# A change to a kernel

A Trainium2 kernel in raw Bass. Each change is traced through the code before it is run; then its result is given, and at the end why.

## The inputs

The reference program's inputs, by name, type and shape:

~~~text
x: float32 [6250, 64]
src: int32 [200000]
dst: int32 [200000]
edge_attr_64: float32 [200000, 64]
edge_weight1: float32 [200000, 1]
L0_gnn_Wa: float32 [64, 64]
L0_gnn_att_w: float32 [128, 1]
L0_gnn_Wg: float32 [64, 64]
L0_gnn_gate_w: float32 [192, 1]
L1_gnn_eng: float32 [64]
L1_gnn_enb: float32 [64]
L1_gnn_eW1: float32 [64, 256]
L1_gnn_eb1: float32 [256]
L1_gnn_eW2: float32 [256, 64]
L1_gnn_eb2: float32 [64]
L1_gnn_Wq: float32 [3, 64, 64]
L1_gnn_bq: float32 [3, 64]
L1_gnn_Wkn: float32 [3, 64, 64]
L1_gnn_bkn: float32 [3, 64]
L1_gnn_Wke: float32 [3, 64, 64]
L1_gnn_bke: float32 [3, 64]
L1_gnn_Wvn: float32 [3, 64, 64]
L1_gnn_bvn: float32 [3, 64]
L1_gnn_Wve: float32 [3, 64, 64]
L1_gnn_bve: float32 [3, 64]
L1_gnn_Wself: float32 [3, 64, 64]
L1_gnn_bself: float32 [3, 64]
L1_gnn_Wih: float32 [3, 64, 64]
L1_gnn_bih: float32 [3, 64]
L1_gnn_Whh: float32 [3, 64, 64]
L1_gnn_bhh: float32 [3, 64]
L1_gnn_Wout: float32 [3, 64, 64]
L1_gnn_bout: float32 [3, 64]
L1_gnn_n1g: float32 [3, 64]
L1_gnn_n1b: float32 [3, 64]
L1_gnn_n2g: float32 [3, 64]
L1_gnn_n2b: float32 [3, 64]
L1_gnn_mW1: float32 [3, 64, 256]
L1_gnn_mb1: float32 [3, 256]
L1_gnn_mW2: float32 [3, 256, 64]
L1_gnn_mb2: float32 [3, 64]
L1_gnn_ng: float32 [64]
L1_gnn_nb: float32 [64]
~~~

## The kernel

This version passes the check below. Parts that the changes do not touch are left out, as marked.

~~~python
import concourse.bass as bass
from concourse import mybir
from contextlib import ExitStack
P = 128
N = 6250
E = 200000
D = 64
H = 8
HD = D // H
L = 3
HID = 4 * D
C = 56
NCH = 28
T = C * NCH
EP = P * T
NT = 49
NPR = (NT + 1) // 2
NP = 2 * NPR * P
# ... lines 19 to 23 left out
NB = len(BLK)
PAIRS = C // 2
PT = C // 8
BIG = 1e30
R0 = 3 + 2 * D
# ... lines 29 to 34 stand in the diff
NTW, NLW = 19, 30
A_DVE = 3 * NB
B_PE, B_ACT, B_DVE = 11, 8, 5
HALVES = (range(0, 3), range(3, NB))
# ... lines 39 to 43 left out
def build(nc, A, out):
    f32, bf16, i32 = mybir.dt.float32, mybir.dt.bfloat16, mybir.dt.int32
    ALU, ACT, AX = mybir.AluOpType, mybir.ActivationFunctionType, mybir.AxisListType
# ... lines 47 to 54 left out
    qexp = dram("qexp", (EP + NP, D))
    st0 = dram("st0", (EP + 1 + P, R0))
    st1 = dram("st1", (EP + 1 + P, R1))
# ... lines 58 to 62 left out
    def chunk_rows(t, width, c):
        return t[0:EP, :].rearrange("(p t) w -> p (t w)", p=P)[:, bass.ds(c * (C * width), C * width)]
    src_pt = A["src"].rearrange("(p t) -> p t", p=P)
    ew_pt = A["edge_weight1"].rearrange("(p t) o -> p (t o)", p=P)
    with ctx:
        def sbx(stack):
            return lambda name, shape, dt=f32: stack.enter_context(nc.sbuf_tensor(name, shape, dt))
        def sem(name):
            return ctx.enter_context(nc.semaphore(name))
        sb = sbx(ctx)
        ident = sb("ident", [P, P])
        onesD = sb("onesD", [P, P])
        cont = sb("cont", [P, T])
        srcI = sb("srcI", [P, 2, C], i32)
        firstI = sb("firstI", [P, 1], i32)
        endI = sb("endI", [P, NT], i32)
        startI = sb("startI", [P, NT], i32)
        fixI = sb("fixI", [P, 1], i32)
# ... lines 81 to 86 stand in the diff
        MX = sb("MX", [P, V1])
        MXT = sb("MXT", [V1, P])
        MT = sb("MT", [V1, P])
        VT = sb("VT", [V1, P])
        sh = sb("sh", [V1, 2, P])
# ... lines 92 to 94 left out
        wide = sb("wide", [P, 2, V1])
        rfix = sb("rfix", [P, R0])
        wfix = sb("wfix", [P, R0])
        Wkvp = sb("Wkvp", [P, 4 * D])
# ... lines 99 to 107 left out
        PS = ctx.enter_context(nc.psum_tensor("PS", [P, 8, 512], f32))
# ... lines 109 to 118 left out
        waits_sp, waits_pool, waits_pe = sem("waits_sp"), sem("waits_pool"), sem("waits_pe")
# ... lines 120 to 133 left out
        st0_out = [sem(f"st0_out{u}") for u in range(2)]
# ... lines 135 to 139 left out
        u_x, u_dve, u_act, u_pe, u_out = (sem(n) for n in ("u_x", "u_dve", "u_act", "u_pe", "u_out"))
        l_w = sem("l_w")
        l_t = sem("l_t")
        a_x, a_pe, a_dve, a_act, h_out = (sem(n) for n in ("a_x", "a_pe", "a_dve", "a_act", "h_out"))
# ... lines 144 to 150 stand in the diff
        done1 = sem("done1")
        kv_ready = sem("kv_ready")
# ... lines 153 to 159 stand in the diff
        first = ExitStack()
        sb = sbx(first)
        Wcat = sb("Wcat", [D, 132])
        Wa_s = sb("Wa_s", [D, D])
# ... lines 164 to 198 left out
        OHW = NT + P
# ... lines 200 to 235 left out
        rows0 = G0f[:, 0:NT * R0].rearrange("p (t w) -> p t w", t=NT)
# ... lines 237 to 239 left out
        tq0 = S0f[:, (2 * NPR + NT) * D:(2 * NPR + 2 * NT) * D].rearrange("p (t d) -> p t d", t=NT)
        n49 = [S0f[:, 2 * (NPR + NT) * D + NT * k:2 * (NPR + NT) * D + NT * (k + 1)] for k in range(8)]
        xT0 = G0f[:, NT * R0:NT * R0 + NW]
        first.close()
# ... lines 244 to 271 stand in the diff
        block = ctx.enter_context(nc.Block())
        @block.sync
        def _(sp):
            loads = ((dstI[:, :], A["dst"].rearrange("(p t) -> p t", p=P)),
# ... lines 276 to 278 left out
                     (gw2r[:, :], A["gate_w"][D:2 * D, :].rearrange("d o -> o d").broadcast_to([P, D])),
                     (W1raw[0:D, :], A["eW1"]), (W1raw[D:P, :], A["eW1"]),
                     (engc[0:D, :], A["eng"].unsqueeze(1)), (engc[D:P, :], A["eng"].unsqueeze(1)),
                     (enbc[:, :], A["enb"].unsqueeze(1)),
# ... lines 283 to 288 left out
            def load_features(g):
                sp.dma_start(xg[:, :, :], A["x"][bass.ds(g * GN, GN), :].rearrange("(t p) d -> p t d", p=P)).then_inc(n0_x, 16)
            load_features(0)
            def col(l, j, name, s):
                for q in range(2):
                    sp.dma_start(cb[q * D:(q + 1) * D, j:j + 1], A[name][bass.ds(l, 1), :].rearrange("o d -> d o"),
                                 allow_slow_non_contiguous=True).then_inc(s, 16)
            def mat(l, dst, name, s, rows=slice(0, D)):
                sp.dma_start(dst, A[name][bass.ds(l, 1), rows, :].rearrange("o a b -> (o a) b")).then_inc(s, 16)
            def table_weights(l):
                for j, name in ((N1G, "n1g"), (N1B, "n1b")):
                    col(l, j, name, l_t)
                for q in range(2):
# ... lines 302 to 309 stand in the diff
            sp.dma_start(s2exp[0:EP, :].rearrange("(p k t) o -> p k (t o)", p=P, k=4),
# ... lines 311 to 319 stand in the diff
            def store_tables(g):
                sp.wait_ge(n0_act, 4 * g + 4)
                sp.dma_start(tab0[bass.ds(g * GN, GN), :].rearrange("(t p) w -> p t w", p=P), tg[:, :, 0:W0]).then_inc(n0_tab, 16)
            with sp.Fori(0, NG - 1) as g:
# ... lines 324 to 327 left out
                sp.sem_inc(n0_free, 1)
# ... lines 329 to 337 left out
            def loads(c, u, index):
                if index:
                    sp.wait_ge(seen0, c + 1)
                    sp.dma_start(srcI[:, u, :], src_pt[:, bass.ds(c * C, C)]).then_inc(idx0[u], 16)
                sp.wait_ge(xe_free, c + 1)
                sp.dma_start(xe[:, u, :, :].rearrange("p c d -> p (c d)"), chunk_rows(A["edge_attr_64"], D, c)).then_inc(xe_in[u], 16)
                sp.wait_ge(done0, c + 1)
                sp.dma_start(ewC[:, u, :], ew_pt[:, bass.ds(c * C, C)]).then_inc(in0[u], 16)
                sp.dma_start(s2C[:, u, :], chunk_rows(s2exp, 1, c)).then_inc(in0[u], 16)
                sp.dma_start(chunk_rows(qexp, D, c).rearrange("p (k n) -> p k n", k=8),
                             zeros[:, :].unsqueeze(1).broadcast_to([P, 8, C * D // 8])).then_inc(zq, 16)
# ... lines 349 to 354 left out
            for u in range(2):
                sp.wait_ge(st0_out[u], 16 * (NCH // 2 + 1))
# ... lines 357 to 360 left out
            sp.wait_ge(zq, 16 * NCH)
            sp.wait_ge(ea_out, 16 * (NCH + 1))
            sp.dma_start(nX, x1Td[:, :]).then_inc(a_x, 16)
            sp.wait_ge(a_x, 16)
            with sp.Fori(0, L) as l:
# ... lines 366 to 368 left out
                for q in range(2):
                    rows = slice(q * D, (q + 1) * D)
# ... lines 371 to 379 left out
                for k in range(NB):
                    hold(sp, waits_sp, a_dve, l * A_DVE + 2 * NB + k + 1)
# ... lines 382 to 386 left out
                hold(sp, waits_sp, q_put, (l + 1) * (16 * NT))
                hold(sp, waits_sp, q_first, (l + 1) * 16)
                sp.dma_start(qexp[0:EP, :].rearrange("(p t) d -> p t d", p=P)[:, 0, :], qb[:, :]).then_inc(q_done, 16)
                hold(sp, waits_sp, q_done, (l + 1) * 16)
                hold(sp, waits_sp, h_out, (l + 1) * 32)
                for k in range(2):
                    hold(sp, waits_sp, a_out[k], (l + 1) * (16 * ((NB + 1 - k) // 2)))
                with sp.Fori(0, NCH // 2) as i:
                    for u in range(2):
# ... lines 396 to 405 stand in the diff
                table_weights(l + 1)
                hold(sp, waits_sp, b_dve, (l + 1) * (B_DVE * NB) + 1)
            for q in range(2):
                for j, name in ((NGC, "ng"), (NBC, "nb")):
                    sp.dma_start(cb[q * D:(q + 1) * D, j:j + 1], A[name].unsqueeze(1), allow_slow_non_contiguous=True).then_inc(c_x, 16)
# ... lines 411 to 418 left out
        def _(pool):
# ... lines 420 to 425 left out
            for first, w in ((0, NT), (NT, P)):
                last = nc.gpsimd.iota(rep[:, first * C:(first + w) * C].rearrange("p (w c) -> p w c", c=C),
                                      [[1, w], [0, C]], base=0, channel_multiplier=0, **exact)
            last.then_inc(pool_c, 1)
# ... lines 430 to 443 left out
            nc.gpsimd.indirect_dma_start(out=rfix[:, 0:W0], out_offset=None, in_=tab0[:, :],
                                         in_offset=IND(ap=firstI[:, 0:1], axis=0)).then_inc(s2_first, 16)
            pool.wait_ge(p_dve, 6)
            pool.wait_ge(idx0[1], 16)
            gathers(1, G0, tab0, lambda t: got0[1])
            with pool.Fori(1, NCH // 2) as i:
                for u in range(2):
# ... lines 451 to 459 stand in the diff
                nc.gpsimd.indirect_dma_start(out=st[:, :], out_offset=IND(ap=fixI[:, 0:1], axis=0),
                                             in_=wfix[:, 0:R], in_offset=None).then_inc(f_put, 16)
                hold(pool, waits_pool, f_put, o * 16 + 16)
# ... lines 463 to 469 stand in the diff
                        hold(pool, waits_pool, a_dve, l * A_DVE + 2 * NB + j // 8 + 1)
                    nc.gpsimd.indirect_dma_start(out=qexp[:, :], out_offset=IND(ap=startI[:, j:j + 1], axis=0),
                                                 in_=q_all[:, j, :], in_offset=None).then_inc(q_put, 16)
                hold(pool, waits_pool, q_dram, l * 16 + 16)
                nc.gpsimd.indirect_dma_start(out=qb[:, :], out_offset=None, in_=tabq[:, :],
                                             in_offset=IND(ap=firstI[:, 0:1], axis=0)).then_inc(q_first, 16)
                for k in range(2):
                    hold(pool, waits_pool, a_out[k], (l + 1) * (16 * ((NB + 1 - k) // 2)))
                hold(pool, waits_pool, h_out, (l + 1) * 32)
                with pool.Fori(0, NCH // 2) as i:
                    for u in range(2):
                        c = 2 * i + u
# ... lines 482 to 488 stand in the diff
            pe.wait_ge(w_in, 16 * NWIN)
            pe.wait_ge(p_dve, 2)
            tr(PS[0:D, 6, 0:D], Wa_s[:, :], ident[0:D, 0:D])
            mm(PS[:, 7, 0:1], W1raw[0:D, 0:P], enbc[:, :], start=True, stop=True)
            mm(PS[:, 7, 1:2], W1raw[0:D, P:2 * P], enbc[:, :], start=True, stop=True).then_inc(p_pe, 1)
            pe.wait_ge(p_dve, 4)
            mm(PS[0:D, 6, 64:66], WaT[:, :], attc[:, :], start=True, stop=True).then_inc(p_pe, 1)
            pe.wait_ge(p_dve, 5)
            zb = zw[:, :].bitcast(bf16)
            mm(PS[0:NT, 7, 0:P], zb[:, 0:NT], zb[:, 0:P], start=True, stop=False, skip_group_check=True)
            def degrees(c, u):
                pe.wait_ge(oh_ready, 2 * c + 2)
                for t in range(C):
                    last = mm(PS[0:NT, 7, 0:P], oh[u][:, t, 0:NT], oh[u][:, t, NT:OHW], start=False, stop=False,
                              skip_group_check=True)
                last.then_inc(oh_used, 1)
            pe.sem_inc(n0_free, 1)
            with pe.Fori(0, NG) as g:
                hold(pe, waits_pe, n0_x, 16 * g + 16)
                for j in range(TG):
                    last = tr(PSf[0:D, 2048 + j * P:2048 + (j + 1) * P], xg[:, j, :], ident[:, :])
                last.then_inc(n0_pe, 1)
                degrees(2 * g, 0)
                pe.wait_ge(n0_act, 4 * g + 1)
                for j in range(TG):
                    last = mm(PSf[:, j * 256:j * 256 + 132], xTg[0:D, j * P:(j + 1) * P], Wcat[:, :], start=True, stop=True)
                last.then_inc(n0_pe, 1)
# ... lines 516 to 519 left out
            mm(PS[0:NT, 7, 0:P], zb[:, 0:NT], zb[:, 0:P], start=False, stop=True, skip_group_check=True).then_inc(p_pe, 1)
            pe.wait_ge(n0_act, 4 * NG)
            pe.wait_ge(p_dve, 6)
            mm(PS[0:NT, 1, 0:1], tri[0:NT, 0:NT], cumR[0:NT, P - 1:P], start=True, stop=True).then_inc(p_pe, 1)
# ... lines 524 to 527 left out
            tr(PS[0:V1, 5, 0:P], F2b[:, :], ident[:, :]).then_inc(p_pe, 1)
            pe.wait_ge(p_dve, PD_END)
            def turn(u, s):
                for j in range(4):
                    t = 8 * s + 2 * j
                    last = tr(PS[:, 0, j * P:(j + 1) * P], xe[:, u, t:t + 2, :].rearrange("p a d -> p (a d)"), ident[:, :])
                last.then_inc(m_pe, 1)
            with pe.Fori(0, NCH // 2) as i:
                for u in range(2):
# ... lines 537 to 539 left out
                    for s in range(PT):
                        pe.wait_ge(m_act, 42 * c + (1 if s == 0 else 6 * s))
                        for r in range(2):
                            for kh in range(2):
                                last = mm(PS[:, 1 + 2 * r + kh, :], W1p[:, r, kh, :], xT8[:, :], start=True, stop=True)
                            last.then_inc(m_pe, 1)
                        if s < PT - 1:
                            turn(u, s + 1)
                        for r in range(2):
                            pe.wait_ge(m_act, 42 * c + 6 * s + 3 + 2 * r)
                            for kh in range(2):
                                last = mm(PS[:, 5, :], W2p[:, kh, r, :], hid8[:, r, kh, :],
                                          start=(r == 0 and kh == 0), stop=(r == 1 and kh == 1))
                        last.then_inc(m_pe, 1)
            def fix(V, o, maxes, fm):
                pe.wait_ge(f_dve, o * 5 + 1)
                if fm is not None:
                    tr(PS[0:D, 2, 0:P], fm, ident[:, :])
                tr(PS[0:V, 0, 0:P], MX[:, 0:V], ident[:, :])
                tr(PS[0:V, 1, 0:P], maxes, ident[:, :]).then_inc(f_pe, 1)
                pe.wait_ge(f_dve, o * 5 + 3)
                if fm is not None:
                    tr(PS[:, 5, 0:D], FMT[:, 1, :], ident[0:D, 0:D])
                tr(PS[:, 3, 0:V], sh[0:V, 0, :], ident[0:V, 0:V])
                tr(PS[:, 4, 0:V], sh[0:V, 1, :], ident[0:V, 0:V]).then_inc(f_pe, 1)
            fix(V0, 0, S0[:, 1, C, 1:1 + V0], S0[:, 1, C, 1 + V0:R0])
            for k in range(NB):
                c0, w = BLK[k]
                pe.wait_ge(u_dve, NB + 2 + k)
                for j in range(w // P):
                    m = c0 // P + j
                    last = tr(PS[:, k, j * P:(j + 1) * P], xn0p[:, m * P:(m + 1) * P], ident[:, :])
                last.then_inc(u_pe, 1)
            def per_block(step, done, sem_, base, first):
                for k in range(NB):
                    hold(pe, waits_pe, sem_, base + first + k + 1)
# ... lines 576 to 579 left out
            with pe.Fori(0, L) as l:
                hold(pe, waits_pe, l_t, (l + 1) * (16 * NTW))
                hold(pe, waits_pe, b_dve, l * (B_DVE * NB) + 1)
# ... lines 583 to 585 left out
                for k in range(NB):
                    c0, w = BLK[k]
                    hold(pe, waits_pe, a_dve, l * A_DVE + NB + k + 1)
                    if k == 0:
                        hold(pe, waits_pe, a_act, (l + 1) * (2 * NB))
                    if k >= 2:
                        hold(pe, waits_pe, a_dve, l * A_DVE + 2 * NB + k - 1)
                    for j in range(w // P):
                        last = mm(PS[:, 4 * (k % 2) + j, 0:6 * D], nH[:, c0 + j * P:c0 + (j + 1) * P], Wqkv[:, :], start=True, stop=True)
                    last.then_inc(a_pe, 1)
                with pe.Fori(0, NCH // 2) as i:
                    for u in range(2):
                        n = l * NCH + 2 * i + u
                        pe.wait_ge(ea_in[u], l * (NCH // 2 * 16) + i * 16 + 16)
                        for s in range(PT):
# ... lines 601 to 618 stand in the diff
                    for j in range(w // P):
                        last = tr(PS[:, k, j * P:(j + 1) * P], nag[:, c0 + j * P:c0 + (j + 1) * P], ident[:, :])
                    return last
                def gates(k, c0, w):
                    mm(PS[:, k, 0:w], Wn[:, 1, :], nB2[:, c0:c0 + w], start=True, stop=False)
                    return mm(PS[:, k, 0:w], Wn[:, 2, :], nH[:, c0:c0 + w], start=False, stop=True)
                def product(i, src):
                    return lambda k, c0, w: mm(PS[:, k, 0:w], Wn[:, i, :], src[:, c0:c0 + w], start=True, stop=True)
                def hidden(kh, q):
                    return lambda k, c0, w: mm(PS[:, k, 0:w], mW1s[:, q, kh * P:(kh + 1) * P], nB5[:, c0:c0 + w], start=True, stop=True)
                def folded(k, c0, w):
                    for n, src in enumerate(HIDDEN):
                        last = mm(PS[:, k, 0:w], mW2s[:, n // 2, n % 2, :], src[:, c0:c0 + w], start=(n == 0), stop=(n == 3))
                    return last
                A_ = l * (B_ACT * NB)
                def on(half, step, sem_, base, steps, awaited):
                    for k in half:
                        hold(pe, waits_pe, sem_, base + after(steps, awaited, k))
                        step(k, *BLK[k]).then_inc(b_pe, 1)
                for half in HALVES:
                    for k in half:
                        hold(pe, waits_pe, sums_ready, l * NB + k + 1)
                        turned(k, *BLK[k]).then_inc(b_pe, 1)
                    if half is HALVES[0]:
                        hold(pe, waits_pe, b_x, l * 32 + 32)
# ... lines 644 to 655 left out
            def tail(step, sem_, first):
                for k in range(NB):
                    pe.wait_ge(sem_, first + k + 1)
                    step(k, *BLK[k]).then_inc(c_pe, 1)
            def back(k, c0, w):
                for j in range(w // P):
                    last = tr(PS[:, k, j * P:(j + 1) * P], nB5[:, c0 + j * P:c0 + (j + 1) * P], ident[:, :])
# ... lines 663 to 668 left out
        def _(act):
            f = nc.scalar.activation
            with act.Fori(0, NG) as g:
                act.wait_ge(n0_pe, 2 * g + 1)
                f(xTg[0:D, :], PSf[0:D, 2048:2048 + GN], ACT.Copy).then_inc(n0_act, 1)
# ... lines 674 to 676 left out
                f(tg[:, :, :], w[:, 0:TG, 0:132], ACT.Copy).then_inc(n0_act, 1)
                f(s2n[:, bass.ds(g * TG, TG)], w[:, 0:TG, 130], ACT.Copy).then_inc(n0_act, 1)
                f(xg1[:, bass.ds(g * TG, TG)], w[:, 0:TG, 131], ACT.Copy).then_inc(n0_act, 1)
# ... lines 680 to 693 left out
            def edges(c, u, ahead):
                features(c, 1)
                for s in range(PT):
# ... lines 697 to 706 left out
                    act.wait_ge(m_pe, 28 * c + (4 * s + 5 if s < PT - 1 else 28))
                    f(eaC[:, 4 * s:4 * s + 4, :].rearrange("p a b -> p (a b)"), PS[:, 5, :], ACT.Identity,
                      bias=b2c[:, 0:1]).then_inc(m_act, 1)
                    if s == PT - 3:
                        act.wait_ge(done0, c + 3)
                        act.dma_start(chunk_rows(st0, R0, c), S0[:, u, 1:C + 1, :].rearrange("p c w -> p (c w)")).then_inc(st0_out[u], 16)
# ... lines 713 to 716 left out
                act.sem_inc(xe_free, 1)
# ... lines 718 to 727 left out
            def fix(V, o, scale):
                act.wait_ge(f_dve, o * 5 + 2)
                f(abE[0:V, :, :], ab[0:V, :, :], ACT.Exp, scale=scale).then_inc(f_act, 1)
                act.wait_ge(f_dve, o * 5 + 4)
                f(abE[:, :, 0:V], ab[:, :, 0:V], ACT.Exp, scale=scale).then_inc(f_act, 1)
# ... lines 733 to 738 left out
            f(n49[0], n49[7], ACT.Sqrt, bias=epsc[:, 0:1], scale=1.0 / D).then_inc(u_act, 1)
            for k in range(NB):
                c0, w = BLK[k]
                act.wait_ge(u_pe, k + 1)
                f(xT0[:, c0:c0 + w], PS[:, k, 0:w], ACT.Copy).then_inc(u_act, 1)
            def per_block(step, done, sem_, base, first):
                for k in range(NB):
                    act.wait_ge(sem_, base + first + k + 1)
# ... lines 747 to 749 left out
            def inverse_root(done, sem_, value, norm, blocks=range(NB)):
# ... lines 751 to 754 left out
                for k in blocks:
                    c0, w = BLK[k]
                    act.wait_ge(ln_ready, norm * NB + k + 1)
                    f(nB4[:, c0:c0 + w], nB4[:, c0:c0 + w], ACT.Exp, scale=-0.5).then_inc(done, 1)
# ... lines 759 to 775 stand in the diff
                    for k in half:
                        act.wait_ge(sem_, base + after(steps, awaited, k))
                        step(k, *BLK[k]).then_inc(b_act, 1)
                for half in HALVES:
                    on(half, lambda k, c0, w: f(nB2[:, c0:c0 + w], PS[:, k, 0:w], ACT.Copy), b_pe, P_, B_PE, 0)
# ... lines 781 to 790 left out
        def _(dve):
            v = nc.vector
            tt, ts, stt, cp, red = v.tensor_tensor, v.tensor_scalar, v.scalar_tensor_tensor, v.tensor_copy, v.tensor_reduce
            scan = v.tensor_tensor_scan
            settle = dve.drain
            def along(ap, shape):
                return ap.unsqueeze(len(shape) - 1).broadcast_to(shape)
            dve.sem_inc(oh_used, 2)
# ... lines 799 to 814 left out
            ts(tri[:, :], iotaR[:, :], iotaC[:, 0:1], None, ALU.is_gt).then_inc(p_dve, 1)
# ... lines 816 to 826 left out
            for r in range(2):
                rows = slice(r * D, (r + 1) * D)
# ... lines 829 to 901 left out
            with dve.Fori(0, NCH // 2) as i:
                for u in range(2):
                    c = 2 * i + u
                    X = xe[:, u, :, :]
                    S, Sb = S0[:, u, :, :], S0[:, 1 - u, :, :]
                    G = G0[:, u, :, :]
# ... lines 908 to 935 left out
                    tt(dd0[:, 0, :], dd0[:, 0, :], S[:, 1:C + 1, 0], ALU.subtract).then_inc(d0_ready, 1)
                    tt(G[:, :, D:2 * D], G[:, :, D:2 * D], along(ewC[:, u, :], [P, C, D]), ALU.mult)
                    dve.wait_ge(sq_ready, c + 1)
                    red(rs8[:, :], sq, AX.X, ALU.add).then_inc(var_ready, 1)
# ... lines 940 to 942 left out
                    tt(X, X, along(rs8[:, :], [P, C, D]), ALU.mult).then_inc(xn_ready, 1)
# ... lines 944 to 950 left out
                    for k in range(D):
                        last = scan(S[:, 1:C + 1, 2 + k], ee0[:, 0, :], G[:, :, k], S[:, 0, 2 + k:3 + k], ALU.mult, ALU.add)
                    settle().then_inc(done0, 1)
            def fix(V, o, state, spread, copied, fm):
                spread()
                settle().then_inc(f_dve, 1)
                dve.wait_ge(f_pe, o * 2 + 1)
                cp(MXT[0:V, :], PS[0:V, 0, 0:P])
                cp(VT[0:V, :], PS[0:V, 1, 0:P])
                if fm:
                    cp(FMT[:, 0, :], PS[0:D, 2, 0:P])
                settle()
                scan(MT[0:V, :], gmask[0:V, :], MXT[0:V, :], -BIG, ALU.add, ALU.max)
                if fm:
                    v.memset(FMT[:, 1, 0:1], -BIG)
                    settle()
                    scan(FMT[:, 1, 1:P], gmask[0:D, 0:P - 1], FMT[:, 0, 0:P - 1], -BIG, ALU.add, ALU.max)
                settle()
                tt(ab[0:V, 0, 1:P], MT[0:V, 0:P - 1], gmask[0:V, 1:P], ALU.add)
                v.memset(ab[0:V, 0, 0:1], -BIG)
                tt(ab[0:V, 1, :], MXT[0:V, :], MT[0:V, :], ALU.subtract)
                settle()
                tt(ab[0:V, 0, 1:P], ab[0:V, 0, 1:P], MT[0:V, 1:P], ALU.subtract).then_inc(f_dve, 1)
                dve.wait_ge(f_act, o * 2 + 1)
                tt(VT[0:V, :], VT[0:V, :], abE[0:V, 1, :], ALU.mult)
                v.memset(sh[0:V, 0, 0:1], -BIG)
                v.memset(sh[0:V, 1, 0:1], 0.0)
                cp(sh[0:V, 0, 1:P], MT[0:V, 0:P - 1])
                settle()
                scan(sh[0:V, 1, 1:P], abE[0:V, 0, 0:P - 1], VT[0:V, 0:P - 1], 0.0, ALU.mult, ALU.add)
                settle().then_inc(f_dve, 1)
                dve.wait_ge(f_pe, o * 2 + 2)
                dve.wait_ge(f_got, o * 16 + 16)
                copied()
                settle()
                tt(wide[:, 0, 0:V], MX[:, 0:V], PS[:, 3, 0:V], ALU.max)
                cp(wide[:, 1, 0:V], PS[:, 4, 0:V])
                settle()
                tt(ab[:, 0, 0:V], PS[:, 3, 0:V], wide[:, 0, 0:V], ALU.subtract)
                tt(ab[:, 1, 0:V], MX[:, 0:V], wide[:, 0, 0:V], ALU.subtract)
# ... lines 991 to 1000 stand in the diff
                tt(wfix[:, first:first + V], wfix[:, first:first + V], wide[:, 1, 0:V], ALU.add)
                settle().then_inc(f_dve, 1)
            def spread0(row):
# ... lines 1004 to 1010 stand in the diff
            for k in range(NB):
                at = slice(8 * k, min(8 * k + 8, NT))
                n = at.stop - at.start
                dve.wait_ge(rows_got[k], 16 * n)
                ts(n49[0][:, at], rows0[:, at, 1], 1e-30, None, ALU.max)
                tt(tp0[:, at, :], rows0[:, at, 3 + D:R0], gw2r[:, :].unsqueeze(1).broadcast_to([P, n, D]), ALU.mult)
                settle()
                v.reciprocal(n49[1][:, at], n49[0][:, at])
                red(n49[6][:, at], tp0[:, at, :], AX.X, ALU.add)
                tt(n49[3][:, at], rows0[:, at, 2 + D], n49[2][:, at], ALU.mult)
# ... lines 1021 to 1037 left out
                tt(xn0[:, at, :], xn0[:, at, :], along(n49[6][:, at], [P, n, D]), ALU.subtract)
                settle()
                tt(tp0[:, at, :], xn0[:, at, :], xn0[:, at, :], ALU.mult)
                settle()
                last = red(n49[7][:, at], tp0[:, at, :], AX.X, ALU.add)
            last.then_inc(u_dve, 1)
            dve.wait_ge(u_act, NB + 1)
            v.reciprocal(n49[1], n49[0])
            settle()
            for k in range(NB):
                at = slice(8 * k, min(8 * k + 8, NT))
# ... lines 1049 to 1061 stand in the diff
                    dve.wait_ge(sem_, base + first + k + 1)
                    step(k, *BLK[k]).then_inc(done, 1)
            def centre(src):
                return lambda k, c0, w: tt(nB5[:, c0:c0 + w], src[:, c0:c0 + w], PS[:, k, 0:w], ALU.subtract)
            def normed(dst, g_, b_):
                def step(k, c0, w):
                    out_ = tt(nB5[:, c0:c0 + w], nB5[:, c0:c0 + w], nB4[:, c0:c0 + w], ALU.mult)
                    if g_ is not None:
                        settle()
                        out_ = ts(dst[:, c0:c0 + w], nB5[:, c0:c0 + w], cb[:, g_:g_ + 1], cb[:, b_:b_ + 1], ALU.mult, ALU.add)
# ... lines 1072 to 1074 left out
            with dve.Fori(0, L) as l:
                dve.wait_ge(l_t, (l + 1) * (16 * NTW))
# ... lines 1077 to 1082 left out
                for k in range(NB):
# ... lines 1084 to 1088 left out
                    kv_ = nkv[k % 2][:, 0:2 * w].rearrange("p (j q w) -> p j q w", q=2, w=2 * D)
                    q_ = q_all[:, 2 * c0 // P:2 * (c0 + w) // P, :].rearrange("p (j q) d -> p j q d", q=2)
                    for q in range(2):
                        tt(kv_[:, :, q, :], s_[:, :, q, D:3 * D],
# ... lines 1093 to 1146 stand in the diff
                def sums(half):
                    for k in half:
# ... lines 1149 to 1160 stand in the diff
                    stt(nB4[:, c0:c0 + w], PS[:, k, 0:w], cb[:, BSELF:BSELF + 1], nB2[:, c0:c0 + w], ALU.add, ALU.subtract)
                    settle()
                    tt(nB4[:, c0:c0 + w], nB4[:, c0:c0 + w], nB3[:, c0:c0 + w], ALU.mult)
                    settle()
# ... lines 1165 to 1201 left out
def kernel(**inputs):
# ... lines 1203 to 1207 left out
    rows = {'x': (NP, 0), 'src': (EP, 0), 'dst': (EP, N), 'edge_attr_64': (EP, 0), 'edge_weight1': (EP, 0)}
# ... lines 1209 to 1224 left out
~~~

## The check

Each version is built for the chip and then run in the instruction-level simulator with its race detector on. The run must end, and the outputs must be finite and agree with the reference within bounds. A version can fail by a data race, a semaphore race, a deadlock, NaN or inf, wrong values, a read of memory that it has not written, or a refusal by the build. The simulator fills memory that was never written with NaN and refuses most reads of bytes that still belong to an earlier tile.

## Change 1, to the kernel above

~~~diff
--- before.py
+++ after.py
@@ -29,6 +29,8 @@
 V0 = 2 + D
 R1 = 2 * H + D
 V1 = H + D
+CX = C + 1
+HV = HD + 1
 W0 = 2 * D + 3
 SCALE = float(HD) ** -0.5
 NWIN = 18
@@ -81,6 +83,7 @@
         gmask = sb("gmask", [V1, P])
         contC = sb("contC", [P, C])
         maskC = sb("maskC", [P, C])
+        lastc = sb("lastc", [P, R1])
         zeros = sb("zeros", [P, C * D // 8])
         iotaFX = sb("iotaFX", [P, 1])
         epsc = sb("epsc", [P, 1])
@@ -144,7 +147,8 @@
         a_out = [sem(f"a_out{k}") for k in range(2)]
         q_dram, q_put, q_first, q_done = (sem(n) for n in ("q_dram", "q_put", "q_first", "q_done"))
         idx1 = [sem(f"idx1_{u}") for u in range(2)]
-        q_in = [sem(f"q_in{u}") for u in range(2)]
+        q_in = sem("q_in")
+        q_flat = sem("q_flat")
         ea_in = [sem(f"ea_in{u}") for u in range(2)]
         got1 = [[sem(f"got1_{u}_{k}") for k in range(PT)] for u in range(2)]
         seen1 = sem("seen1")
@@ -153,7 +157,9 @@
         k_used = sem("k_used")
         v_moved = sem("v_moved")
         d1_ready, e1_ready = sem("d1_ready"), sem("e1_ready")
-        st1_out = [sem(f"st1_out{u}") for u in range(2)]
+        st1_out = sem("st1_out")
+        st1_pad = sem("st1_pad")
+        s_rows = sem("s_rows")
         sums_ready = sem("sums_ready")
         b_x, b_pe, b_dve, b_act, b_out = (sem(n) for n in ("b_x", "b_pe", "b_dve", "b_act", "b_out"))
         c_x, c_pe, c_dve, c_act, c_out = (sem(n) for n in ("c_x", "c_pe", "c_dve", "c_act", "c_out"))
@@ -244,28 +250,36 @@
         second = ExitStack()
         sb = sbx(second)
         G1 = sb("G1", [P, 2, C, 2 * D])
-        Q1 = sb("Q1", [P, 2, C, D])
-        PR = sb("PR", [P, C, D])
-        S1 = sb("S1", [P, 2, C + 1, R1])
+        QQ = sb("QQ", [P, C * D + D * CX])
+        PX = sb("PX", [P, V1 * CX])
+        SX = sb("SX", [P, R1, CX])
+        S1 = sb("S1", [P, C, R1])
         EA = sb("EA", [P, 2, PAIRS, P])
-        al1 = sb("al1", [P, C, H])
-        dd1 = sb("dd1", [P, 2, C, H])
-        ee1 = sb("ee1", [P, 2, C, H])
+        al1 = sb("al1", [P, H, CX])
+        dd1 = sb("dd1", [P, 2, H, CX])
+        mask8 = sb("mask8", [P, H, CX])
         qb = sb("qb", [P, D])
-        ql = sb("ql", [P, D])
-        qlb = sb("qlb", [P, D])
         G1f = G1[:, :, :, :].rearrange("p u c w -> p (u c w)")
         EAf = EA[:, :, :, :].rearrange("p u a b -> p (u a b)")
         nX, nH, nB2, nB3 = (G1f[:, k * NW:(k + 1) * NW] for k in range(4))
         nB4, nB5 = (EAf[:, k * NW:(k + 1) * NW] for k in range(2))
-        Q1f = Q1[:, :, :, :].rearrange("p u c w -> p (u c w)")
-        PRf = PR[:, :, :].rearrange("p c w -> p (c w)")
+        Q1f, PRf = QQ[:, :], PX[:, :]
+        Q1 = QQ[:, 0:C * D].rearrange("p (c d) -> p c d", d=D)
+        Qf = QQ[:, C * D:].rearrange("p (d x) -> p d x", x=CX)
+        PR = PX[:, 0:C * D].rearrange("p (c d) -> p c d", d=D)
+        SXf = SX[:, :, :].rearrange("p r x -> p (r x)")
+        cont8 = PS[:, 6, 0:H * CX].rearrange("p (h x) -> p h x", x=CX)
+        ee1 = PS[:, 7, 0:H * C].rearrange("p (h t) -> p h t", t=C)
         q_all = PRf[:, 0:2 * NPR * D].rearrange("p (t d) -> p t d", d=D)
         nag = PRf[:, 0:2 * NPR * D]
         rows1 = Q1f[:, 0:NT * R1].rearrange("p (t w) -> p t w", t=NT)
         rden = Q1f[:, 4000:4000 + NT * H].rearrange("p (t h) -> p t h", t=NT)
         HIDDEN = (nH, nB2, nB3, nB4)
         nkv = [Q1f[:, 4608 + 1024 * k:4608 + 1024 * (k + 1)] for k in range(2)]
+        def kv_of(b):
+            return PS[:, b:b + 2, :].rearrange("p k (t w) -> p (k t) w", w=2 * D)
+        def sums_of(x):
+            return x[:, H:R1, :].rearrange("p (h j) x -> p h j x", j=HV)
         def hold(eng, passed, s, value):
             eng.wait_ge(s, value)
             eng.sem_inc(passed, 1)
@@ -302,8 +316,8 @@
                     rows = slice(q * D, (q + 1) * D)
                     for j, name in enumerate(("Wq", "Wkn", "Wvn")):
                         mat(l, Wqkv[rows, (3 * q + j) * D:(3 * q + j + 1) * D], name, l_t)
-                    mat(l, Wkvp[rows, q * D:(q + 1) * D], "Wke", l_t)
-                    mat(l, Wkvp[rows, (2 + q) * D:(3 + q) * D], "Wve", l_t)
+                    for j, name in enumerate(("Wke", "Wve")):
+                        mat(l, Wkvp[rows, (2 * q + j) * D:(2 * q + j + 1) * D], name, l_t)
                 for j, name in enumerate(("bq", "bkn", "bvn", "bke", "bve")):
                     sp.dma_start(bqkv[:, j, :], A[name][bass.ds(l, 1), :].broadcast_to([P, D])).then_inc(l_t, 16)
             sp.wait_ge(p_dve, 1)
@@ -311,9 +325,9 @@
                          zeros[:, 0:T // 4].unsqueeze(1).broadcast_to([P, 4, T // 4])).then_inc(p_z, 16)
             sp.dma_start(st0[EP:EP + 1, :], zeros[0:1, 0:R0]).then_inc(st0_out[0], 16)
             sp.dma_start(st0[EP + 1:EP + 1 + P, :], zeros[:, 0:R0]).then_inc(st0_out[1], 16)
-            sp.dma_start(st1[EP:EP + 1, :], zeros[0:1, 0:R1]).then_inc(st1_out[0], 16)
+            sp.dma_start(st1[EP:EP + 1, :], zeros[0:1, 0:R1]).then_inc(st1_pad, 16)
             sp.dma_start(st1[EP + 1:EP + 2, :], zeros[0:1, 0:R1]).then_inc(ea_out, 16)
-            sp.dma_start(st1[EP + 2:EP + 1 + P, :], zeros[0:P - 1, 0:R1]).then_inc(st1_out[1], 16)
+            sp.dma_start(st1[EP + 2:EP + 1 + P, :], zeros[0:P - 1, 0:R1]).then_inc(st1_pad, 16)
             for u in range(2):
                 sp.dma_start(srcI[:, u, :], src_pt[:, u * C:(u + 1) * C]).then_inc(idx0[u], 16)
             table_weights(0)
@@ -396,10 +410,11 @@
                         c = 2 * i + u
                         sp.wait_ge(seen1, l * NCH + c + 1)
                         sp.dma_start(srcI[:, u, :], src_pt[:, bass.ds(c * C, C)]).then_inc(idx1[u], 16)
+                        sp.wait_ge(q_flat, l * NCH + c + 1)
+                        sp.dma_start(QQ[:, 0:C * D], chunk_rows(qexp, D, c)).then_inc(q_in, 16)
                         sp.wait_ge(done1, l * NCH + c + 1)
                         sp.dma_start(EA[:, u, :, :].rearrange("p a b -> p (a b)"),
                                      eaT[bass.ds(c, 1), :, :].rearrange("o p n -> (o p) n")).then_inc(ea_in[u], 16)
-                        sp.dma_start(Q1[:, u, :, :].rearrange("p c d -> p (c d)"), chunk_rows(qexp, D, c)).then_inc(q_in[u], 16)
                 hold(sp, waits_sp, f_dve, l * 5 + 10)
                 sp.dma_start(nH, hTd[:, :]).then_inc(b_x, 16)
                 sp.dma_start(nX, xTd[:, :]).then_inc(b_x, 16)
@@ -451,9 +466,9 @@
                     pool.wait_ge(idx0[u], 16 * i + 16)
                     hold(pool, waits_pool, done0, 2 * i + u + 1)
                     gathers(u, G0, tab0, lambda t: got0[u])
-            def fix_and_fetch(st, R, o, outs, stored, rows):
-                for u in range(2):
-                    hold(pool, waits_pool, outs[u], stored)
+            def fix_and_fetch(st, R, o, outs, rows):
+                for out_, stored in outs:
+                    hold(pool, waits_pool, out_, stored)
                 nc.gpsimd.indirect_dma_start(out=rfix[:, 0:R], out_offset=None, in_=st[:, :],
                                              in_offset=IND(ap=fixI[:, 0:1], axis=0)).then_inc(f_got, 16)
                 hold(pool, waits_pool, f_dve, o * 5 + 5)
@@ -463,7 +478,8 @@
                 for j in range(NT):
                     nc.gpsimd.indirect_dma_start(out=rows[:, j, :], out_offset=None, in_=st[:, :],
                                                  in_offset=IND(ap=endI[:, j:j + 1], axis=0)).then_inc(rows_got[j // 8], 16)
-            fix_and_fetch(st0, R0, 0, st0_out, 16 * (NCH // 2 + 1), rows0)
+            fix_and_fetch(st0, R0, 0, [(st0_out[u], 16 * (NCH // 2 + 1)) for u in range(2)], rows0)
+            pool.wait_ge(st1_pad, 32)
             with pool.Fori(0, L) as l:
                 for j in range(NT):
                     if j % 8 == 0:
@@ -482,7 +498,7 @@
                         pool.wait_ge(idx1[u], l * (NCH // 2 * 16) + i * 16 + 16)
                         hold(pool, waits_pool, done1, l * NCH + c + 1)
                         gathers(u, G1, tabkv, lambda t: got1[u][t // 8])
-                fix_and_fetch(st1, R1, l + 1, st1_out, l * (NCH // 2 * 16) + 16 * (NCH // 2 + 1), rows1)
+                fix_and_fetch(st1, R1, l + 1, [(st1_out, (l + 1) * (16 * NCH))], rows1)
         @block.tensor
         def _(pe):
             mm, tr = nc.tensor.matmul, nc.tensor.transpose
@@ -601,18 +617,17 @@
                             pe.wait_ge(got1[u][s], l * (NCH // 2 * 128) + i * 128 + 128)
                             if s == PT - 1:
                                 pe.sem_inc(seen1, 1)
-                            b = 2 * (s % 4)
-                            pe.wait_ge(k_used, n * PT + s + (2 if s < 3 else 1))
-                            pe.wait_ge(v_moved, n * PT + s + (2 if s < 3 else 1))
+                            b = 2 * ((u * PT + s) % 3)
+                            free = 2 if u == 0 and s < 2 else 1
+                            pe.wait_ge(v_moved, n * PT + s + free)
                             for k in range(2):
-                                mm(PS[:, b + k, :], ident[:, :], G1[:, u, 8 * s:8 * s + 8, k * D:(k + 1) * D],
+                                mm(PS[:, b + k, :], ident[:, :], G1[:, u, 8 * s + 4 * k:8 * s + 4 * k + 4, :],
                                    start=True, stop=False, skip_group_check=True)
                             for j in range(4):
-                                for k in range(2):
-                                    last = mm(PS[:, b + k, P * j:P * j + P], EA[:, u, 4 * s + j, :], Wkvp[:, k * P:(k + 1) * P],
-                                              start=False, stop=True, skip_group_check=True)
+                                last = mm(PS[:, b + j // 2, 2 * P * (j % 2):2 * P * (j % 2) + 2 * P], EA[:, u, 4 * s + j, :], Wkvp[:, :],
+                                          start=False, stop=True, skip_group_check=True)
                             last.then_inc(kv_ready, 1)
-                fix(V1, l + 1, S1[:, 1, C, H:R1], None)
+                fix(V1, l + 1, lastc[:, H:R1], None)
                 hold(pe, waits_pe, l_w, (l + 1) * (16 * NLW))
                 B = l * (B_DVE * NB) + 1
                 def turned(k, c0, w):
@@ -759,17 +774,34 @@
             with act.Fori(0, L) as l:
                 per_block(square, a_act, a_dve, l * A_DVE, 0)
                 inverse_root(a_act, a_pe, lambda k: l * (3 * NB) + NB + k + 1, 2 * l)
-                with act.Fori(0, NCH // 2) as i:
-                    for u in range(2):
-                        n = l * NCH + 2 * i + u
-                        for s in range(PT):
-                            b = 2 * (s % 4)
-                            act.wait_ge(kv_ready, n * PT + s + 1)
-                            f(G1[:, u, 8 * s:8 * s + 8, D:2 * D], PS[:, b + 1, :].rearrange("p (t d) -> p t d", t=8), ACT.Copy).then_inc(v_moved, 1)
-                        act.wait_ge(d1_ready, n + 1)
-                        f(ee1[:, :, :, :], dd1[:, :, :, :], ACT.Exp, scale=SCALE).then_inc(e1_ready, 1)
-                        act.wait_ge(done1, n + 3)
-                        act.dma_start(chunk_rows(st1, R1, 2 * i + u), S1[:, u, 1:C + 1, :].rearrange("p c w -> p (c w)")).then_inc(st1_out[u], 16)
+                def query(n):
+                    act.wait_ge(q_in, n * 16 + 16)
+                    act.wait_ge(k_used, n * PT + 3)
+                    f(Qf[:, :, 1:CX], Q1.rearrange("p c d -> p d c"), ACT.Copy).then_inc(q_flat, 1)
+                def edges1(c, u, ahead):
+                    n = l * NCH + c
+                    for s in range(PT):
+                        b = 2 * ((u * PT + s) % 3)
+                        act.wait_ge(k_used, n * PT + s + 4)
+                        f(G1[:, u, 8 * s:8 * s + 8, D:2 * D], kv_of(b)[:, :, D:2 * D], ACT.Copy).then_inc(v_moved, 1)
+                    if ahead:
+                        query(n + 1)
+                    act.wait_ge(d1_ready, n + 1)
+                    f(ee1, dd1[:, 1, :, 1:CX], ACT.Exp, scale=SCALE).then_inc(e1_ready, 1)
+                    f(sums_of(SX)[:, :, HD, 1:CX], dd1[:, 1, :, 1:CX], ACT.Exp, scale=SCALE).then_inc(e1_ready, 1)
+                    f(PX[:, :].rearrange("p (h j x) -> p h j x", h=H, j=HV),
+                      dd1[:, 0, :, :].unsqueeze(2).broadcast_to([P, H, HV, CX]), ACT.Exp, scale=SCALE).then_inc(e1_ready, 1)
+                    act.wait_ge(done1, n + 3)
+                    act.wait_ge(st1_out, n * 16 + 16)
+                    f(S1[:, :, :], SX[:, :, 1:CX].rearrange("p r c -> p c r"), ACT.Copy).then_inc(s_rows, 1)
+                    act.wait_ge(s_rows, n + 2)
+                    act.dma_start(chunk_rows(st1, R1, c), S1[:, :, :].rearrange("p c w -> p (c w)")).then_inc(st1_out, 16)
+                query(l * NCH)
+                with act.Fori(0, NCH // 2 - 1) as i:
+                    edges1(2 * i, 0, True)
+                    edges1(2 * i + 1, 1, True)
+                edges1(NCH - 2, 0, True)
+                edges1(NCH - 1, 1, False)
                 fix(V1, l + 1, SCALE)
                 P_ = l * (B_PE * NB)
                 def on(half, step, sem_, base, steps, awaited):
@@ -991,10 +1023,10 @@
                 settle().then_inc(f_dve, 1)
                 dve.wait_ge(f_act, o * 2 + 2)
                 return
-            def join(V, first, nmax, R, fm):
+            def join(V, first, maxes, R, fm):
                 tt(wide[:, 1, 0:V], wide[:, 1, 0:V], abE[:, 0, 0:V], ALU.mult)
                 tt(wfix[:, first:first + V], rfix[:, first:first + V], abE[:, 1, 0:V], ALU.mult)
-                cp(wfix[:, 0:nmax], wide[:, 0, 0:nmax])
+                cp(wfix[:, 0:first], maxes)
                 if fm:
                     tt(wfix[:, R - D:R], rfix[:, R - D:R], PS[:, 5, 0:D], ALU.max)
                 settle()
@@ -1004,7 +1036,7 @@
                 cp(MX[:, 0:V0 - 1], row[:, 0:1].broadcast_to([P, V0 - 1]))
                 v.memset(MX[:, V0 - 1:V0], 0.0)
             fix(V0, 0, None, lambda: spread0(S0[:, 1, C, :]), lambda: spread0(rfix), True)
-            join(V0, 1, 1, R0, True)
+            join(V0, 1, wide[:, 0, 0:1], R0, True)
             ts(n49[3], degn[:, :], 1.0, None, ALU.max)
             settle()
             v.reciprocal(n49[2], n49[3])
@@ -1049,13 +1081,17 @@
                 tt(xn0[:, at, :], xn0[:, at, :], along(n49[1][:, at], [P, at.stop - at.start, D]), ALU.mult).then_inc(u_dve, 1)
             dve.wait_ge(u_out, 16)
             dve.wait_ge(ea_out, 16 * (NCH + 1))
-            v.memset(S1[:, 1, C, :], 0.0)
-            v.memset(qlb[:, :], 0.0)
+            v.memset(SX[:, :, C:CX], 0.0)
+            v.memset(Qf[:, :, 0:1], 0.0)
+            v.memset(dd1[:, 0, :, 0:1], -BIG)
             settle()
             dve.sem_inc(done1, 2)
             dve.sem_inc(seen1, 2)
-            dve.sem_inc(k_used, 4)
-            dve.sem_inc(v_moved, 4)
+            dve.sem_inc(k_used, 3)
+            dve.sem_inc(v_moved, 3)
+            dve.sem_inc(q_flat, 1)
+            dve.sem_inc(s_rows, 1)
+            dve.sem_inc(st1_out, 16)
             dve.sem_inc(b_dve, 1)
             def per_block(step, done, sem_, base, first):
                 for k in range(NB):
@@ -1093,54 +1129,51 @@
                            bkv[:, :, :].rearrange("p a d -> p (a d)").unsqueeze(1).broadcast_to([P, w // P, 2 * D]), ALU.add)
                         tt(q_[:, :, q, :], s_[:, :, q, 0:D], bqkv[:, 0, :].unsqueeze(1).broadcast_to([P, w // P, D]), ALU.add)
                     settle().then_inc(a_dve, 1)
+                v.memset(cont8[:, :, 0:1], 0.0)
                 with dve.Fori(0, NCH // 2) as i:
                     for u in range(2):
                         c = 2 * i + u
                         n = l * NCH + c
-                        S, Sb = S1[:, u, :, :], S1[:, 1 - u, :, :]
-                        Q, Qb = Q1[:, u, :, :], Q1[:, 1 - u, :, :]
-                        G = G1[:, u, :, :]
-                        cp(contC[:, :], cont[:, bass.ds(c * C, C)])
-                        dve.wait_ge(st1_out[u], l * (16 * (NCH // 2)) + i * 16 + 16)
-                        cp(S[:, 0, :], Sb[:, C, :])
+                        cp(cont8[:, :, 1:CX], cont[:, bass.ds(c * C, C)].unsqueeze(1).broadcast_to([P, H, C]))
+                        cp(al1[:, :, 0:1], SX[:, 0:H, C:CX])
                         settle()
-                        ts(maskC[:, :], contC[:, :], -1.0, BIG, ALU.add, ALU.mult)
-                        dve.wait_ge(q_in[u], l * (16 * (NCH // 2)) + i * 16 + 16)
-                        cp(ql[:, :], qlb[:, :])
+                        ts(mask8[:, :, :], cont8, -1.0, BIG, ALU.add, ALU.mult)
+                        dve.wait_ge(q_flat, n + 2)
+                        for h in range(H):
+                            rows = QQ[:, C * D + h * HD * CX:C * D + (h + 1) * HD * CX]
+                            scan(rows, PS[:, 6, 0:H * CX], rows, 0.0, ALU.mult, ALU.add)
                         settle()
-                        for k in range(D):
-                            scan(Q[:, :, k], contC[:, :], Q[:, :, k], ql[:, k:k + 1], ALU.mult, ALU.add)
+                        cp(Qf[:, :, 0:1], Qf[:, :, C:CX])
+                        for s in range(PT):
+                            b = 2 * ((u * PT + s) % 3)
+                            dve.wait_ge(kv_ready, n * PT + s + 1)
+                            tt(PR[:, 8 * s:8 * s + 8, :], kv_of(b)[:, :, 0:D],
+                               Qf[:, :, 1 + 8 * s:9 + 8 * s].rearrange("p d t -> p t d"), ALU.mult).then_inc(k_used, 1)
                         settle()
-                        cp(qlb[:, :], Q[:, C - 1, :])
-                        for s in range(PT):
-                            b = 2 * (s % 4)
-                            dve.wait_ge(kv_ready, n * PT + s + 1)
-                            tt(PR[:, 8 * s:8 * s + 8, :], PS[:, b, :].rearrange("p (t d) -> p t d", t=8),
-                               Q[:, 8 * s:8 * s + 8, :], ALU.mult).then_inc(k_used, 1)
+                        red(al1[:, :, 1:CX].rearrange("p h t -> p t h"), PR.rearrange("p t (h d) -> p t h d", h=H), AX.X, ALU.add)
+                        dve.wait_ge(s_rows, n + 1)
+                        cp(SX[:, H:R1, 0:1], SX[:, H:R1, C:CX])
                         settle()
-                        red(al1[:, :, :], PR[:, :, :].rearrange("p t (h d) -> p t h d", h=H), AX.X, ALU.add)
+                        scan(SXf[:, 0:H * CX], mask8[:, :, :].rearrange("p h x -> p (h x)"), al1[:, :, :].rearrange("p h x -> p (h x)"),
+                             -BIG, ALU.add, ALU.max)
                         settle()
-                        for h in range(H):
-                            scan(S[:, 1:C + 1, h], maskC[:, :], al1[:, :, h], S[:, 0, h:h + 1], ALU.add, ALU.max)
+                        tt(dd1[:, 0, :, 1:CX], SX[:, 0:H, 0:C], mask8[:, :, 1:CX], ALU.add)
+                        tt(dd1[:, 1, :, 1:CX], al1[:, :, 1:CX], SX[:, 0:H, 1:CX], ALU.subtract)
                         settle()
-                        tt(dd1[:, 0, :, :], S[:, 0:C, 0:H], along(maskC[:, :], [P, C, H]), ALU.add)
-                        tt(dd1[:, 1, :, :], al1[:, :, :], S[:, 1:C + 1, 0:H], ALU.subtract)
+                        tt(dd1[:, 0, :, 1:CX], dd1[:, 0, :, 1:CX], SX[:, 0:H, 1:CX], ALU.subtract).then_inc(d1_ready, 1)
+                        dve.wait_ge(e1_ready, 3 * n + 1)
+                        tt(sums_of(SX)[:, :, 0:HD, 1:CX], G1[:, u, :, D:2 * D].rearrange("p t (h d) -> p h d t", h=H),
+                           ee1.unsqueeze(2).broadcast_to([P, H, HD, C]), ALU.mult)
                         settle()
-                        tt(dd1[:, 0, :, :], dd1[:, 0, :, :], S[:, 1:C + 1, 0:H], ALU.subtract).then_inc(d1_ready, 1)
-                        dve.wait_ge(e1_ready, n + 1)
-                        vals = G[:, :, D:2 * D].rearrange("p t (h d) -> p t h d", h=H)
-                        tt(vals, vals, along(ee1[:, 1, :, :], [P, C, H, HD]), ALU.mult)
-                        for h in range(H):
-                            scan(S[:, 1:C + 1, H + h], ee1[:, 0, :, h], ee1[:, 1, :, h], S[:, 0, H + h:H + h + 1], ALU.mult, ALU.add)
-                        settle()
-                        for k in range(D):
-                            scan(S[:, 1:C + 1, 2 * H + k], ee1[:, 0, :, k // HD], G[:, :, D + k], S[:, 0, 2 * H + k:2 * H + k + 1], ALU.mult, ALU.add)
+                        dve.wait_ge(e1_ready, 3 * n + 3)
+                        scan(SXf[:, H * CX:], PX[:, :], SXf[:, H * CX:], 0.0, ALU.mult, ALU.add)
                         settle().then_inc(done1, 1)
+                cp(lastc[:, :], SX[:, :, C])
+                settle()
                 def spread1(row):
-                    cp(MX[:, 0:H], row[:, 0:H])
-                    cp(MX[:, H:V1].rearrange("p (h d) -> p h d", h=H), along(row[:, 0:H], [P, H, HD]))
-                fix(V1, l + 1, None, lambda: spread1(S1[:, 1, C, :]), lambda: spread1(rfix), False)
-                join(V1, H, H, R1, False)
+                    cp(MX[:, 0:V1].rearrange("p (h j) -> p h j", h=H), along(row[:, 0:H], [P, H, HV]))
+                fix(V1, l + 1, None, lambda: spread1(lastc), lambda: spread1(rfix), False)
+                join(V1, H, wide[:, 0, 0:V1].rearrange("p (h j) -> p h j", h=H)[:, :, 0], R1, False)
                 dve.wait_ge(l_w, (l + 1) * (16 * NLW))
                 tt(bgc[:, :], cb[:, BIH:BIH + 1], cb[:, BHH:BHH + 1], ALU.add)
                 v.memset(nag[:, NT * D:], 0.0)
@@ -1149,12 +1182,13 @@
                         c0, w = BLK[k]
                         t0, t1 = 2 * c0 // P, min(2 * (c0 + w) // P, NT)
                         dve.wait_ge(rows_got[k], (l + 2) * (16 * (t1 - t0)))
-                        ts(rden[:, t0:t1, :], rows1[:, t0:t1, H:2 * H], 1e-16, None, ALU.add)
+                        won = rows1[:, t0:t1, H:R1].rearrange("p t (h j) -> p t h j", j=HV)
+                        ts(rden[:, t0:t1, :], won[:, :, :, HD], 1e-16, None, ALU.add)
                         settle()
                         v.reciprocal(rden[:, t0:t1, :], rden[:, t0:t1, :])
                         settle()
                         tt(nag[:, t0 * D:t1 * D].rearrange("p (t h d) -> p t h d", h=H, d=HD),
-                           rows1[:, t0:t1, 2 * H:R1].rearrange("p t (h d) -> p t h d", h=H),
+                           won[:, :, :, 0:HD],
                            rden[:, t0:t1, :].unsqueeze(3).broadcast_to([P, t1 - t0, H, HD]), ALU.mult)
                         settle().then_inc(sums_ready, 1)
                 def mix(k, c0, w):
~~~

### Trace

1. Hunks in order.
 - Constants CX=57 and HV=9. `lastc` [P,80] is added.
 - Semaphores: `q_in` becomes single; `q_flat`, `st1_pad` and `s_rows` are new; `st1_out` becomes single.
 - Buffers QQ, PX, SX, a single S1, and column-padded al1/dd1/mask8. `cont8` sits in bank 6 and `ee1` in bank 7.
 - Wkvp columns are reordered to K,V per edge of a pair.
 - Two of the three pad stores of st1 now increment `st1_pad`. The SP query load waits on `q_flat`.
 - `fix_and_fetch` takes a list of (semaphore, value).
 - PE uses three bank pairs (0, 2, 4) instead of four.
 - ACT gains `query` and `edges1`.
 - DVE: `join` takes `maxes`, the pre-increments change, the scans become long row scans, and rows1 is read as `won`.

2. Space. The second stack held Q1 7168, PR 3584, S1 9120, al1 448, dd1 896, ee1 896 and ql/qlb/qb 192, which is 22304 floats. It now holds 7232+4104+4560+4480+456+912+456+64 = 22264. `lastc` adds 80 floats, so growth is at most 320 bytes; the total cannot be formed and growth is small.

3. Wkvp and PE. For q=0, K goes to columns 0:64 and V to 64:128; for q=1, to 128:192 and 192:256. Pair j writes bank `b + j // 2` at 256*(j%2), which is edge t=2j at (t%4)*128. The identity matmul moves four edges of 128 columns, filling one bank. `kv_of` reads eight edges of width 128 over two banks, so the layouts agree. Each bank's first matmul has start=True over all 512 columns, so the later ones accumulate on set bits. The zeroing of Wkvp's off-diagonal blocks is in lines left out.

4. Is a bank pair reused too early? `b` is 2*((u*7+s)%3). Chunk u=0 uses 0,2,4,0,2,4,0 and u=1 uses 2,4,0,2,4,0,2. With g=n*7+s, pair g normally follows g-3, which needs g-2 moves plus 3 initial, so `free`=1. For u=0, s=0 the last user of bank 0 is u=1 s=5, which is g-2; for s=1 it is u=1 s=6, again g-2. Both need g+2, and `free = 2 if u == 0 and s < 2` gives it. For s=2, bank 4 was last used at u=1 s=4, well before. ACT moves V only after `act.wait_ge(k_used, n * PT + s + 4)`, so v_moved covers the DVE read as well.

5. Banks 6 and 7. Bank 6 is written and read by DVE only during the chunk loop: `v.memset(cont8[:, :, 0:1], 0.0)` once per layer, after the QKV blocks have been evacuated, then the `cp` of columns 1:57. Bank 7: ACT writes ee1 after d1_ready n+1, DVE reads after e1_ready 3n+1, and the next write needs d1_ready n+2, which follows that read. Each tensor_tensor or scan has one PSUM input, which the Trainium skill's PSUM page allows on VectorE.

6. Query path. Chunk 0: q_flat starts at 1, so SP's wait for 1 passes; the load makes q_in 16; ACT's `query` needs k_used 3 (initial) and makes q_flat 2; DVE waits n+2=2. Chunk 1's load waits 2. A middle trip, n=10: ACT needs k_used 73 = 3+70, all products of chunk 9, before overwriting Qf, and those follow the `cp` of column C in the DVE's FIFO queue. Last trip: `edges1(NCH - 1, 1, False)` makes no further query, and the next layer's `query(l * NCH)` does. Could SP's new wait cause a deadlock? query(n-1) is issued in edges1(n-2) after its V moves, which need only chunk n-2's own loads. No cycle.

7. Does nkv destroy the zeroed Qf column? nkv covers QQ 4608:6656, so column 0 of many rows holds finite leftovers. At column 1 the scan multiplies that by the first `cont`. The old qlb likewise carried the previous layer's value into chunk 0, so the first `cont` had to cancel it; the line that writes cont is left out. The leftovers are finite in any case.

8. The maximum scan. mask8 column 0 is (0-1)*BIG, so the state becomes the carry in al1 column 0. The sums scan has PX column 0 = exp(-BIG*SCALE)=0, because dd1[:,0,:,0] is set to -BIG once and no other line writes it. So the carry in SX column 0 restarts each row. `cp(SX[:, H:R1, 0:1], ...)` reads column C before d1_ready lets ACT write the denominators. PX is wholly rewritten by ACT after the `red` has read PR, and DVE waits 3n+3 before scanning it.

9. Output copy. ACT waits done1 n+3 (2 initial), copies SX to S1, and increments s_rows to n+2, which the store waits for. DVE waits s_rows n+1 before overwriting SX, so the copy of chunk n-1 is complete. S1 is single: does the copy overwrite a store in flight? `act.wait_ge(st1_out, n * 16 + 16)` with `dve.sem_inc(st1_out, 16)` means stores 0..n-1 are complete. This holds, and it fixes the count: after k stores the value is 16+16k.

10. The reader of st1. Pool now runs `fix_and_fetch(st1, R1, l + 1, [(st1_out, (l + 1) * (16 * NCH))], rows1)`. Does that value cover all 28 stores? In layer 0 it waits for 448. The DVE's initial 16 plus 27 stores is 16+432 = 448. The complete value is 464. So Pool passes when store 26 has landed. Store 27 is issued only after ACT's own wait for 27*16+16 = 448, the same value, so at that moment it has not finished and may not have been issued. Layers 1 and 2 wait 896 and 1344 against complete values of 912 and 1360, the same shortfall. The old code waited 16*(NCH//2+1) per semaphore, where the extra 16 was the pad; the pads have moved to `st1_pad`, but the new initial 16 is not in the Pool value.

11. Does another chain order store 27 before the gathers? Pool's later waits are f_dve, f_put and f_got. DVE's fix waits on f_pe, f_act and f_got; ACT's fix waits on f_dve, and ACT does not wait for its own DMA. The completion of store 27 increments only `st1_out`, whose next reader is the next layer's first `edges1`. The Trainium skill's DMA page tells a DMA reading what another wrote to wait for that DMA's completion semaphore and says that neither queue nor engine orders the two. Store 27 writes rows t=1512..1567 of every partition of st1. Pool gathers rows at endI, whose segment ends fall across the whole edge range, and writes rows at fixI. These overlap in DRAM with no order.

12. Remaining places. `won` splits the 72 sums as h,j with the denominator at j=8, matching SX. `spread1` and `maxes` take one maximum per head. `st1_pad` reaches 32 from two DMAs, waited once. The three e1_ready increments per chunk match.

13. Weighing. The layouts, bank rotation and query handshake close. The one fault is the Pool wait, short by 16 in every layer on every schedule. The last chunk's store to st1 runs unordered with the gathers from st1, and the race detector should meet it at the end of layer 0. Stale rows would be the consequence, but the unordered access is reported first. Forecast: a data race in DRAM.

Verdict before the run: it fails with a data race (chance of passing: 4 in 100).

### Result

The version failed with a data race.

~~~text
RaceCondition: Single-core race (core 0)
READ(st1) without proper synchronization with prior op WRITE(st1) that updates st1_out to 464, but this READ only waited on st1_out >= 448. Both are SDMA packets (numbered per (queue, engine) ring, over the whole run, in the order their producers registered them): prior is packets on HWDGE queue of Activation (qActDynamicHW) engines 0,1,2,3,4,5,6,7,8,9,10,11,12,13,14,15 (#83 on engine 0); current is packet #3290 on SWDGE queue 0 (qPoolDynamic) engine 4: different DMA queues, and nothing but a waited semaphore orders packets across queues. Remedy: wait the earlier DMA's semaphore before issuing [cut]
Prior Instruction I-4666 : ACT DMACopy wait:S[s_rows]>=R[Activation_tmp_4615] out=[dt.float32@st1_set+120960:[[125440, 128], [1, 4480]]] in=[dt.float32@S1_set:[[4480, 128], [1, 4480]]] queue=qActDynamicHW mode=Copy oob_is_err=True cce_op=AluOpType.bypass single_packet=False ant_dge_precooked=True  update:S[st1_out]+=16
Current Instruction I-2082 :  PL DMACopy out=[dt.float32@QQ_set:[[7232, 128], [1, 80]]] in=[dt.float32@st1_set:[[80, 200833], [1, 80]], dt.int32@endI_set:[[49, 128], [1, 1]], R[Pool_last_index_2080]] queue=qPoolDynamic mode=Copy oob_is_err=True cce_op=AluOpType.bypass single_packet=False ant_dge_precooked=False  update:S[rows_got0]+=16
~~~

## Trying a fix

Step 10 found it: `st1_out` stands at 464 once the last chunk's store lands, while Pool's `fix_and_fetch` waits for `(l + 1) * (16 * NCH)`, 448 in layer 0. The wait must also count the 16 from `dve.sem_inc(st1_out, 16)`, in every layer.

~~~diff
--- before.py
+++ after.py
@@ -499,5 +499,5 @@
                         hold(pool, waits_pool, done1, l * NCH + c + 1)
                         gathers(u, G1, tabkv, lambda t: got1[u][t // 8])
-                fix_and_fetch(st1, R1, l + 1, [(st1_out, (l + 1) * (16 * NCH))], rows1)
+                fix_and_fetch(st1, R1, l + 1, [(st1_out, (l + 1) * (16 * NCH) + 16)], rows1)
         @block.tensor
         def _(pe):
~~~

Pool now waits for 464, 912 and 1360, the values after all 28 stores of each layer, so the last store lands before the gathers from st1. The values are reached: the next layer's stores come only after this layer's fix, so no deadlock arises. The remaining risk is a fault that the race hid, in the gathers into QQ, the bank rotation, numerical values or later layers; steps 3 to 9 and 12 found none. Chance of passing: 84 in 100.

The patched version passed the check.

The pass confirms that waiting for 464, 912 and 1360 removes the reported race and that every handshake still ends; the outputs agree with the reference in the simulator, and the patched version was not run on a chip. The reason given above for the absence of a deadlock does not carry it: the values are reached because none of a layer's 28 stores waits for Pool's fix of that layer. That the next layer's stores come later shows only that they cannot fill this layer's count. The patch cures the fault with no more order than needed. It gives up only the overlap of the last store with Pool's reads of `st1`, which was never legal, and keeps the whole change.

## Why change 1 failed

The deciding rule stands in the Trainium skill's DMA page: before a DMA that reads what an earlier DMA wrote, wait for the earlier one's full completion count; the same queue or engine is no substitute. Before the change, `16 * (NCH // 2 + 1)` on each of the two semaphores counted a pad store's 16 and so covered every store. On a chip the gather could return stale rows of the last chunk; that corruption was not run.

The trace in hindsight. Step 10 decided it, and step 11 correctly found no other chain.

One detail of step 11 is false: Pool does not wait on `f_got`. Its `fixI` gather raises that semaphore and DVE awaits it, while `fix_and_fetch` holds only on the store count, `f_dve` and `f_put`, so the conclusion of the step stands.

Step 3 rested on left-out lines for the zeroed blocks of `Wkvp`, and step 7 for the first `cont`. The patched version's pass bears both out for the simulator, along with the bank rotation, the `q_flat` handshake and the `won` layout, since it differs from the failing version only in the Pool count.

To carry over. When a change merges completion semaphores or gives one an initial credit, recompute every waiter's threshold as credit plus all the increments it must cover, including waiters on other engines.
